# A change to a kernel

A Trainium2 kernel in Tile. Each change is traced through the code before it is run; then its result is given, and at the end why.

## The inputs

The reference program's inputs, by name, type and shape:

~~~text
x: float32 [16, 48, 48, 96]
L0_conv_in_proj_w: float32 [384, 96]
L0_conv_conv_w: float32 [3, 3, 1, 192]
L0_conv_conv_b: float32 [192]
L0_conv_x_proj_w: float32 [4, 38, 192]
L0_conv_dt_proj_w: float32 [4, 192, 6]
L0_conv_dt_proj_b: float32 [4, 192]
L0_conv_A_log: float32 [4, 192, 16]
L0_conv_Ds: float32 [4, 192]
L0_conv_out_proj_w: float32 [96, 192]
L0_conv_e1_w: float32 [384, 192]
L0_conv_e1_b: float32 [384]
L0_conv_bn1_g: float32 [384]
L0_conv_bn1_b: float32 [384]
L0_conv_bn1_m: float32 [384]
L0_conv_bn1_v: float32 [384]
L0_conv_e2_w: float32 [3, 3, 1, 384]
L0_conv_e2_b: float32 [384]
L0_conv_bn2_g: float32 [384]
L0_conv_bn2_b: float32 [384]
L0_conv_bn2_m: float32 [384]
L0_conv_bn2_v: float32 [384]
L0_conv_e3_w: float32 [96, 384]
L0_conv_e3_b: float32 [96]
L0_conv_se1_w: float32 [48, 96]
L0_conv_se1_b: float32 [48]
L0_conv_se2_w: float32 [96, 48]
L0_conv_se2_b: float32 [96]
L0_ffn_W1: float32 [384, 96]
L0_ffn_b1: float32 [384]
L0_ffn_W2: float32 [96, 384]
L0_ffn_b2: float32 [96]
L1_conv_in_proj_w: float32 [384, 96]
L1_conv_conv_w: float32 [192, 1, 3, 3]
L1_conv_conv_b: float32 [192]
L1_conv_x_proj_w: float32 [4, 38, 192]
L1_conv_dt_proj_w: float32 [4, 192, 6]
L1_conv_dt_proj_b: float32 [4, 192]
L1_conv_A_logs: float32 [768, 16]
L1_conv_Ds: float32 [768]
L1_conv_out_norm_g: float32 [192]
L1_conv_out_norm_b: float32 [192]
L1_conv_out_proj_w: float32 [96, 192]
L1_ffn_W1: float32 [384, 96]
L1_ffn_b1: float32 [384]
L1_ffn_W2: float32 [96, 384]
L1_ffn_b2: float32 [96]
~~~

## The kernel

This version passes the check below.

~~~python
import collections
import inspect
import itertools
from contextlib import ExitStack
import numpy as np
import concourse.bass as bass
import concourse.tile as tile
from concourse import mybir
from concourse._compat import with_exitstack
from concourse.masks import make_identity
F32 = mybir.dt.float32
F16 = mybir.dt.float16
F8 = mybir.dt.float8e5
AF = mybir.ActivationFunctionType
ALU = mybir.AluOpType
AX = mybir.AxisListType
NB = 16
HW = 48
L = HW * HW
DM = 96
DI = 192
NS = 16
DR = 6
NT = L // 128
HID = 384
PW = HW + 2
SUB = 384
CH = 2 * SUB
NCH = L // CH
ND = 32
NG = 4
GROUPS = NS // NG
STEPS = 2 * NCH * 12 * GROUPS
SPARE = 1.0
_P = np.arange(128)
KK = np.stack([np.zeros(128, int), (_P >= 64).astype(int), np.ones(128, int)])
DD = np.stack([_P, 128 + _P % 64, _P])
DB = 128 + _P % 64
class Pack:
    def __init__(self):
        self.at, self.n, self.parts = {}, 0, []
    def add(self, name, a):
        a = np.asarray(a)
        a = a.reshape(a.shape[0], -1)
        self.at[name] = (self.n, a.shape[1], a.shape[0])
        self.n += a.shape[1]
        self.parts.append(a)
    def array(self):
        out = np.zeros((128, self.n), np.float32)
        for (at, width, rows), a in zip(self.at.values(), self.parts):
            out[:rows, at : at + width] = a
        return out
def pack_scan(pk, t, in_proj_w, conv_w, conv_b, x_proj_w, dt_proj_w, dt_proj_b, a_log, ds, out_w):
    wt = in_proj_w.T
    pk.add(t + "wxa", wt[:, :128])
    pk.add(t + "wxb", wt[:, DB])
    pk.add(t + "wza", wt[:, DI : DI + 128])
    pk.add(t + "wzb", wt[:, DI + 128 :])
    pairs = np.zeros((128, 6), np.float32)
    pairs[:64, :3], pairs[64:, :3], pairs[:64, 3:] = conv_w[128:, 0::3], conv_w[128:, 1::3], conv_w[128:, 2::3]
    pk.add(t + "cw", np.concatenate([conv_w[:128], pairs], 1))
    pk.add(t + "cb", np.stack([conv_b[:128], conv_b[DB]], 1))
    wbc = np.zeros((128, 3, 4, NS, 2), np.float32)
    wdt = np.zeros((128, 3, 4, DR), np.float32)
    dtw = np.zeros((4, DR, 2, 3, 128), np.float32)
    vec = np.zeros((128, 2, 3), np.float32)
    dsv = np.zeros((128, 2, 3), np.float32)
    al = np.zeros((ND, NG, 2, 3, 4, GROUPS), np.float32)
    for pair in range(2):
        for j in range(3):
            k = 2 * pair + KK[j]
            rows = x_proj_w[k, :, DD[j]]
            for kk in range(2):
                on = KK[j] == kk
                wdt[on, j, 2 * pair + kk] = rows[on, :DR]
                wbc[on, j, 2 * pair + kk, :, 0] = rows[on, DR : DR + NS]
                wbc[on, j, 2 * pair + kk, :, 1] = rows[on, DR + NS :]
                dtw[2 * pair + kk, :, pair, j, on] = dt_proj_w[k, DD[j]][on]
            vec[:, pair, j] = dt_proj_b[k, DD[j]]
            dsv[:, pair, j] = ds[k, DD[j]]
            rates = a_log[k, DD[j]].reshape(4, ND, GROUPS, NG)
            al[:, :, pair, j] = rates.transpose(1, 3, 0, 2)
    pk.add(t + "wbc", wbc)
    pk.add(t + "wdt", wdt)
    pk.add(t + "dtw", dtw.reshape(4 * DR, -1))
    pk.add(t + "dtb", vec)
    pk.add(t + "ds", dsv)
    pk.add(t + "al", al.reshape(128, -1))
    pk.add(t + "owa", out_w.T[:128])
    pk.add(t + "owb", out_w.T[128:])
def cols(v, n=3):
    return np.asarray(v).reshape(n, 128).T
def folds():
    return np.repeat(np.eye(ND, dtype=np.float32), NG, 0)
def sub(ap):
    return ap.rearrange("p (q f) -> p q f", f=SUB)
def img(ap, w=HW):
    return ap.rearrange("p (h w) -> p h w", w=w)
def swapped(ap):
    return ap.rearrange("p (w h) -> p h w", h=HW)
NQ = L // SUB
PQ = SUB // HW
TQ = SUB // 128
class Net:
    def __init__(self, ctx, tc, wpack, at, b2, ffw):
        self.tc, self.nc = tc, tc.nc
        nc = self.nc
        pool = lambda name, **kw: ctx.enter_context(tc.tile_pool(name=name, **kw))
        self.const = pool("const", bufs=1)
        self.dram = pool("dram", bufs=1, space=bass.MemoryType.DRAM)
        self.small = pool("small", bufs=2)
        self.sw = pool("sw", bufs=2)
        self.ps = pool("ps", bufs=2, space=bass.MemoryType.PSUM)
        self.psy = pool("psy", bufs=1, space=bass.MemoryType.PSUM)
        self.big = pool("big", bufs=6)
        self.one = pool("one", bufs=1)
        self.work = pool("work", bufs=2)
        self.pq = pool("pq", bufs=2, space=bass.MemoryType.PSUM)
        self.w = self.const.tile([128, wpack.shape[1]], F32, name="wpack_sb")
        self.at = at
        half = wpack.shape[1] // 2
        nc.sync.dma_start(self.w[:, :half], wpack[:, :half])
        nc.scalar.dma_start(self.w[:, half:], wpack[:, half:])
        self.ident = self.const.tile([128, 128], F32, name="ident")
        make_identity(nc, self.ident)
        self.ones = self.const.tile([128, 1], F32, name="ones")
        nc.vector.memset(self.ones, 1.0)
        self.centre = self.const.tile([128, 4, DI], F32, name="centre")
        nc.vector.memset(self.centre, -1.0 / DI)
        nc.vector.memset(self.centre[64:, 1, :], 0.0)
        nc.vector.memset(self.centre[:64, 2, :], 0.0)
        for k, n, at in ((0, slice(0, 128), 0), (1, slice(0, 64), 128), (2, slice(64, 128), 128), (3, slice(0, 128), 0)):
            c = self.centre[n, k, at : at + n.stop - n.start]
            nc.vector.tensor_tensor(c, c, self.ident[n, n], ALU.add)
        self.ident16 = self.const.tile([128, 128], F16, name="ident16")
        nc.vector.tensor_copy(self.ident16, self.ident)
        self.ones16 = self.const.tile([128, 128], F16, name="ones16")
        nc.vector.memset(self.ones16, 0.0)
        nc.vector.memset(self.ones16[:1, :], 1.0)
        self.eps = {}
        for e in (1e-6, 1e-5):
            self.eps[e] = self.const.tile([128, 1], F32, name=f"eps{len(self.eps)}")
            nc.vector.memset(self.eps[e], e)
        self.a, self.skip = {}, {}
        for t in ("l0", "l1"):
            a = self.const.tile([128, 2 * 12 * GROUPS], F32, name=t + "_a")
            nc.scalar.activation(a, self.get(t + "al"), AF.Exp)
            nc.vector.tensor_scalar_mul(a, a, -1.0)
            self.a[t] = a
            d = self.small.tile([128, 3], F32, name="dsum")
            dv = self.get(t + "ds")
            nc.vector.tensor_tensor(d, dv[:, 0:3], dv[:, 3:6], ALU.add)
            self.skip[t] = self.const.tile([128, 3, 128], F32, name=t + "_skip")
            for j in range(3):
                nc.vector.tensor_scalar_mul(self.skip[t][:, j, :], self.ident, d[:, j : j + 1])
        self.bn = {}
        for t, bias in (("bn1", "e1b"), ("bn2", "e2b")):
            s = self.const.tile([128, 3], F32, name=t + "_s")
            nc.scalar.activation(s, self.get(t + "v"), AF.Sqrt, bias=self.eps[1e-5])
            nc.vector.reciprocal(s, s)
            nc.vector.tensor_tensor(s, s, self.get(t + "g"), ALU.mult)
            b = self.const.tile([128, 3], F32, name=t + "_b")
            nc.vector.tensor_tensor(b, self.get(bias), self.get(t + "m"), ALU.subtract)
            nc.vector.tensor_tensor(b, b, s, ALU.mult)
            nc.vector.tensor_tensor(b, b, self.get(t + "b"), ALU.add)
            self.bn[t] = (s, b)
        self.ow1 = {}
        for v, name in (("g", "ong"), ("b", "onb")):
            for i, half in enumerate("ab"):
                n = (128, 64)[i]
                o = self.const.tile([n, DM], F32, name=f"ow{half}{v}")
                nc.vector.tensor_scalar_mul(o, self.get("l1ow" + half), self.get(name)[:n, i : i + 1])
                self.ow1[v, half] = o
        self.ff = {}
        for i, t in enumerate(("l0", "l1")):
            st = self.bigt([128, HID + 3 * DM], "st")
            nc.sync.dma_start(st, ffw[:, i])
            w8 = self.const.tile([128, HID + 3 * DM], F8, name=t + "_w8")
            nc.vector.tensor_copy(w8, st, saturate=False)
            b8 = self.small.tile([128, 3], F8, name="b8")
            nc.vector.tensor_copy(b8, self.get(t + "b1"), saturate=False)
            b1 = self.const.tile([128, 3], F32, name=t + "_b1")
            nc.vector.tensor_copy(b1, b8)
            b2s = self.small.tile([128, DM], F32, name="b2s")
            nc.scalar.dma_start(b2s, b2[i : i + 1, :].broadcast_to([128, DM]))
            b28 = self.small.tile([128, DM], F8, name="b28")
            nc.vector.tensor_copy(b28, b2s, saturate=False)
            b2q = self.const.tile([128, TQ * DM], F16, name=t + "_b2")
            for k in range(TQ):
                nc.vector.tensor_copy(b2q[:, k * DM : (k + 1) * DM], b28)
            self.ff[t] = (w8, b1, b2q)
        self.taps = {}
        twice = self.small.tile([128, 128], F32, name="twice")
        for i in range(2):
            nc.vector.tensor_tensor(
                twice[:, 64 * i : 64 * i + 64], self.ident[:, :64], self.ident[:, 64:], ALU.add
            )
        for name, w, at, of, n in (
            ("l0a", "l0cw", 0, self.ident, 9),
            ("l0b", "l0cw", 9, twice, 6),
            ("l1a", "l1cw", 0, self.ident, 9),
            ("l1b", "l1cw", 9, twice, 6),
            ("e0", "e2w", 0, self.ident, 9),
            ("e1", "e2w", 9, self.ident, 9),
            ("e2", "e2w", 18, self.ident, 9),
        ):
            dg = self.one.tile([128, 9, 128], F32, name="dg")
            nc.vector.memset(dg, 0.0)
            for k in range(n):
                nc.vector.tensor_scalar_mul(dg[:, k, :], of, self.get(w)[:, at + k : at + k + 1])
            d = self.dram.tile([128, 9 * 128], F32, name="taps_" + name)
            nc.sync.dma_start(d, dg.rearrange("p k m -> p (k m)"))
            self.taps[name] = d
        self.load = {"gp": 0.0, "ve": 0.0}
        self.s = []
        for i in range(2):
            d = lambda name, shape: self.dram.tile(shape, F32, name=f"{name}_{i}")
            self.s.append(
                {
                    "x": d("x", [128, NT * DM]),
                    "xt": d("xt", [DM, L]),
                    "u": [d(f"u{j}", [128, L]) for j in range(3)],
                    "y": [d(f"y{j}", [128, L]) for j in range(3)],
                    "bc": d("bc", [4 * NS, NCH * 2 * CH]),
                    "dd": {(p, j): d(f"dd{p}{j}", [128, NCH * 2 * CH]) for p in range(2) for j in range(3)},
                }
            )
    def get(self, name):
        at, width, rows = self.at[name]
        return self.w[:rows, at : at + width]
    def bigt(self, shape, name, dt=F32):
        return self.big.tile(shape, dt, name=name, tag="big")
    def pst(self, name="pst"):
        return self.pq.tile([128, 512], F32, name=name, tag="pq")
    def piped(self, n, weight, *stages, by=2):
        vals = [None] * n
        n2 = n // by
        assert n2 * by == n
        for t in range(n2 + len(stages) - 1):
            for k in reversed(range(len(stages))):
                for q in range(by * (t - k), by * (t - k + 1)) if 0 <= t - k < n2 else ():
                    vals[q] = stages[k](q, vals[q])
            yield weight
    def columns(self, weight, put, *terms, by=2):
        nc = self.nc
        def product(q, _):
            o = self.pst()
            for k, (w, y) in enumerate(terms):
                y = y(q) if callable(y) else img(y[:, q * SUB : (q + 1) * SUB])
                nc.tensor.matmul(
                    img(o[: w.shape[1], :SUB]), lhsT=w, rhs=y, start=(k == 0), stop=(k == len(terms) - 1)
                )
            return o
        yield from self.piped(NQ, weight, product, put, by=by)
    def gp(self, us):
        self.load["gp"] += us
    def ve(self, us):
        self.load["ve"] += us
    def norm(self, x, eps):
        nc = self.nc
        m = self.small.tile([128, NT], F32, name="m")
        nc.vector.tensor_reduce(m, x, AX.X, ALU.add)
        nc.vector.tensor_scalar_mul(m, m, -1.0 / DM)
        self.ve(2.4)
        yield 1
        xm = self.bigt([128, NT, DM], "xm")
        for i in range(NT):
            nc.scalar.activation(xm[:, i, :], x[:, i, :], AF.Identity, bias=m[:, i : i + 1])
            if i % 3 == 2:
                yield 0.8
        sq = self.bigt([128, NT, DM], "sq")
        for i in range(2):
            at = slice(i * NT // 2, (i + 1) * NT // 2)
            nc.scalar.activation(sq[:, at], xm[:, at], AF.Square)
            yield 0.8
        s = self.small.tile([128, NT], F32, name="s")
        nc.vector.tensor_reduce(s, sq, AX.X, ALU.add)
        self.ve(2)
        yield 1
        nc.scalar.activation(s, s, AF.Sqrt, bias=self.eps[eps], scale=1.0 / DM)
        yield 1.5
        r = self.small.tile([128, NT], F32, name="r")
        nc.vector.reciprocal(r, s)
        yield 1
        for i in range(NT):
            nc.scalar.activation(xm[:, i, :], xm[:, i, :], AF.Identity, scale=r[:, i : i + 1])
            if i % 3 == 2:
                yield 0.8
        return xm
    def channels_first(self, xn, dt, name):
        nc = self.nc
        xt = self.bigt([DM, L], name, dt)
        def turned(q, _):
            p = self.pst()
            for i in range(TQ):
                nc.tensor.transpose(p[:DM, i * 128 : (i + 1) * 128], xn[:, TQ * q + i, :], self.ident)
            return p
        def put(q, p):
            out = xt[:, q * SUB : (q + 1) * SUB]
            if dt == F32:
                nc.scalar.copy(out, p[:DM, :SUB])
            else:
                nc.scalar.activation(out, p[:DM, :SUB], AF.Identity, saturate=False)
        yield from self.piped(NQ, 0.9, turned, put)
        return xt
    def padded(self, name):
        nc = self.nc
        p = self.bigt([128, PW * PW], name)
        nc.gpsimd.memset(p[:, : PW + 1], 0.0)
        sides = p[:, PW - 2 : PW - 2 + PW * (PW - 1)].rearrange("p (r w) -> p r w", w=PW)
        nc.gpsimd.memset(sides[:, :, 0:3], 0.0)
        nc.gpsimd.memset(p[:, PW * (PW - 1) :], 0.0)
        return p
    def inside(self, p, q, x=1):
        return img(p, PW)[:, 1 + PQ * q : 1 + PQ + PQ * q, x : x + HW]
    def diagonals(self, name):
        dg = self.one.tile([128, 9, 128], F32, name="dg")
        self.nc.sync.dma_start(dg.rearrange("p k m -> p (k m)"), self.taps[name])
        return dg
    def conv(self, p, dg, put, half=False):
        nc = self.nc
        if half:
            taps = [(k, 0, 128) for k in range(3)] + [(k, 2, 64) for k in range(3)]
        else:
            taps = [(*divmod(k, 3), 128) for k in range(9)]
        last = None
        for q in range(NQ):
            o = self.pst()
            for k, (i, j, n) in enumerate(taps):
                nc.tensor.matmul(
                    img(o[:, :SUB]),
                    lhsT=dg[:n, k, :],
                    rhs=img(p[:n], PW)[:, PQ * q + i : PQ * q + i + PQ, j : j + HW],
                    start=(k == 0),
                    stop=(k == len(taps) - 1),
                )
                if k == 2 and last is not None:
                    put(q - 1, last)
                if k % 3 == 2:
                    yield 0.95
            last = o
        yield 0.5
        put(NQ - 1, last)
        yield 0.8
    def before(self, t, s, x):
        nc = self.nc
        xn = yield from self.norm(x, 1e-6)
        xt = yield from self.channels_first(xn, F32, "xt")
        nc.sync.dma_start(s["xt"], xt)
        u = [None] * 3
        cb = self.get(t + "cb")
        for name, half in (("wxa", "a"), ("wxb", "b")):
            dg = self.diagonals(t + half)
            p = self.padded(name)
            def pixels(q, o):
                if half == "a":
                    nc.scalar.copy(self.inside(p, q), img(o[:, :SUB]))
                else:
                    nc.scalar.copy(self.inside(p[:64], q), img(o[:64, :SUB]))
                    nc.scalar.copy(self.inside(p[64:], q, 0), img(o[64:, :SUB]))
            yield from self.columns(0.9 if half == "a" else 1.2, pixels, (self.get(t + name), xt))
            if half == "a":
                u[0] = self.bigt([128, L], "u0")
                def put(q, o):
                    nc.scalar.activation(
                        u[0][:, q * SUB : (q + 1) * SUB], o[:, :SUB], AF.Identity, bias=cb[:, 0:1]
                    )
                yield from self.conv(p, dg, put)
                nc.scalar.activation(u[0], u[0], AF.Silu)
                yield 2
                nc.sync.dma_start(s["u"][0], u[0])
                u[2] = self.bigt([128, L], "u2")
                for i in range(3):
                    at = slice(i * HW // 3, (i + 1) * HW // 3)
                    nc.scalar.copy(swapped(u[2])[:, at], img(u[0])[:, at])
                    yield 1
                nc.sync.dma_start(s["u"][2], u[2])
            else:
                u[1] = self.bigt([128, L], "u1")
                def put(q, o):
                    nc.scalar.activation(
                        u[1][:64, q * SUB : (q + 1) * SUB], o[:64, :SUB], AF.Identity, bias=cb[:64, 1:2]
                    )
                    nc.scalar.activation(
                        swapped(u[1][64:])[:, PQ * q : PQ * q + PQ, :],
                        img(o[64:, :SUB]),
                        AF.Identity,
                        bias=cb[64:, 1:2],
                    )
                yield from self.conv(p, dg, put, True)
                nc.scalar.activation(u[1], u[1], AF.Silu)
                yield 2
                nc.sync.dma_start(s["u"][1], u[1])
        wbc = self.get(t + "wbc").rearrange("p (j m) -> p j m", j=3)
        wdt = self.get(t + "wdt").rearrange("p (j m) -> p j m", j=3)
        dts = self.bigt([4 * DR, L], "dts")
        def put(q, o):
            nc.scalar.copy(dts[:, q * SUB : (q + 1) * SUB], o[: 4 * DR, :SUB])
        yield from self.columns(1, put, *((wdt[:, j, :], u[j]) for j in range(3)), by=1)
        rows = {}
        def put(q, o):
            c, half = divmod(q, 2)
            if half == 0:
                rows[c] = self.work.tile([128, CH], F32, name="row", tag="w3")
            nc.scalar.copy(rows[c][:, half * SUB : (half + 1) * SUB], o[:, :SUB])
            if half == 1:
                to = s["bc"].rearrange("r (c w f) -> r c w f", c=NCH, w=2)[:, c]
                nc.sync.dma_start(to, rows[c])
        yield from self.columns(1, put, *((wbc[:, j, :], u[j]) for j in range(3)), by=1)
        dtw = self.get(t + "dtw").rearrange("p (a m) -> p a m", m=128)
        def inputs(pair, j, dl):
            to = s["dd"][pair, j].rearrange("p (c w f) -> p c w f", c=NCH, w=2)
            for c in range(NCH):
                du = self.work.tile([128, CH], F32, name="du", tag="w3")
                cs = slice(c * CH, (c + 1) * CH)
                nc.gpsimd.tensor_tensor(du, dl[:, cs], u[j][:, cs], ALU.mult)
                self.gp(1.82)
                if c == 0:
                    nc.sync.dma_start(to[:, :, 0, :], dl.rearrange("p (c f) -> p c f", c=NCH))
                nc.sync.dma_start(to[:, c, 1, :], du)
                yield
        beside = iter(())
        for pair in range(2):
            for j in range(3):
                col = 3 * pair + j
                dl = self.bigt([128, L], "dl")
                def put(q, o):
                    nc.scalar.activation(
                        dl[:, q * SUB : (q + 1) * SUB],
                        o[:, :SUB],
                        AF.Identity,
                        bias=self.get(t + "dtb")[:, col : col + 1],
                    )
                for w in self.columns(1, put, (dtw[:, col, :], dts)):
                    next(beside, None)
                    yield w
                nc.scalar.activation(dl, dl, AF.Softplus)
                yield 2
                beside = inputs(pair, j, dl)
        for _ in beside:
            yield 1.3
    def scans(self, phases):
        nc, tc = self.nc, self.tc
        steps = []
        for f, (t, s, _, _) in enumerate(phases):
            for pair in range(2):
                for c in range(NCH) if pair == 0 else reversed(range(NCH)):
                    for j in range(3):
                        for i in range(0, 4, 2):
                            for g in range(GROUPS):
                                steps += [(f, t, s, pair, c, j, i + k, g) for k in range(2)]
        rates = {t: a.rearrange("p (a b i g) -> p a b i g", a=2, b=3, i=4) for t, a in self.a.items()}
        todo = [work for _, _, work, _ in phases]
        total = [w for _, _, _, w in phases]
        given = [0.0] * len(phases)
        ds, bcs, firsts, cur, pys, hcs = {}, {}, {}, {}, {}, {}
        folds, done = collections.deque(), []
        kept = {"carry": None, "before": None, "here": True}
        def ready(f):
            assert f == 0 or todo[f - 1] is None, "what a scan reads is not written yet"
        def load_d(tile):
            f, t, s, pair, c, j, i, g = steps[tile // 2 * 2 * GROUPS + tile % 2]
            ready(f)
            d = self.sw.tile([128, 2, CH], F32, name="d", bufs=4)
            rows = s["dd"][pair, j][32 * i : 32 * i + 32, c * 2 * CH : (c + 1) * 2 * CH]
            nc.sync.dma_start(d.rearrange("p w f -> p (w f)"), rows.unsqueeze(1).broadcast_to([ND, NG, 2 * CH]))
            ds[tile] = d
        def load_bc(block, g):
            f, t, s, pair, c, j, i, _ = steps[block * 6 * GROUPS]
            ready(f)
            b = self.sw.tile([128, 2, CH], F32, name="bc", bufs=6)
            at = (2 * pair + KK[j][32 * i]) * NS + g * NG
            rows = s["bc"][at : at + NG, c * 2 * CH : (c + 1) * 2 * CH]
            nc.sync.dma_start(b.rearrange("p w f -> p (w f)"), rows.unsqueeze(0).broadcast_to([ND, NG, 2 * CH]))
            bcs[block, g] = b
        def load_first(group):
            f, t, s, pair, c, j, i, g = steps[group * 4 * GROUPS]
            ready(f)
            firsts[group] = self.sw.tile([128, CH], F32, name="first", bufs=1)
            nc.sync.dma_start(firsts[group], s["u" if pair == 0 else "y"][j][:, c * CH : (c + 1) * CH])
        def of(n):
            return ds[n // (2 * GROUPS) * 2 + n % 2], bcs[n // (6 * GROUPS), n // 2 % GROUPS]
        def decays(n):
            f, t, s, pair, c, j, i, g = steps[n]
            a = self.ps.tile([128, 2, 512], F32, name="a", tag="ps").rearrange("p q f -> p (q f)")[:, :CH]
            nc.scalar.activation(a, of(n)[0][:, 0, :], AF.Exp, scale=rates[t][:, pair, j, i, g : g + 1])
            cur["a", n] = a
        def added(n):
            d, bc = of(n)
            b = self.sw.tile([128, CH], F32, name="b", bufs=4)
            nc.gpsimd.tensor_tensor(b, d[:, 1, :], bc[:, 0, :], ALU.mult)
            cur["b", n] = b
        def folded(n, hcs):
            f, t, s, pair, c, j, i, g = steps[n]
            group = n // (4 * GROUPS)
            if (i, g) == (0, 0):
                py = self.psy.tile([128, 2, 512], F32, name="py")
                pys[group] = py
                first = firsts.pop(group)
                for q in range(2):
                    nc.tensor.matmul(
                        py[:, q, :SUB],
                        lhsT=self.skip[t][:, j, :] if pair == 0 else self.ident,
                        rhs=first[:, q * SUB : (q + 1) * SUB],
                        start=True,
                        stop=False,
                    )
                if (group + 1) * 4 * GROUPS % STEPS:
                    load_first(group + 1)
            py = pys[group]
            for q in range(2):
                for k in range(2):
                    nc.tensor.matmul(
                        py[32 * (i + k) : 32 * (i + k) + 32, q, :SUB],
                        lhsT=self.fold,
                        rhs=hcs[k][:, q * SUB : (q + 1) * SUB],
                        start=False,
                        stop=(g == GROUPS - 1),
                    )
            if (i, g) == (2, GROUPS - 1):
                done.append(group)
        def stored(group):
            f, t, s, pair, c, j, i, g = steps[group * 4 * GROUPS]
            yt = self.sw.tile([128, CH], F32, name="yt", bufs=1)
            nc.scalar.copy(sub(yt), pys.pop(group)[:, :, :SUB])
            nc.sync.dma_start(s["y"][j][:, c * CH : (c + 1) * CH], yt)
        def step(n):
            f, t, s, pair, c, j, i, g = steps[n]
            if (j, i, g) == (0, 0, 0):
                kept["before"] = kept["carry"] if c != (0, NCH - 1)[pair] else None
                kept["carry"] = self.sw.tile([128, 12 * GROUPS], F32, name="carry")
            way = (lambda ap: ap) if pair == 0 else (lambda ap: ap[:, ::-1])
            last = CH - 1 if pair == 0 else 0
            at = (4 * j + i) * GROUPS + g
            start = 0.0 if kept["before"] is None else kept["before"][:, at : at + 1]
            a, b, cc = cur.pop(("a", n)), cur.pop(("b", n)), of(n)[1][:, 1, :]
            load = self.load
            load["gp"] = max(load["gp"], load["ve"] - 4.0)
            here = load["gp"] + 2 * 1.82 > load["ve"] + 1.81 + SPARE
            load["gp"] += 1.82 if here else 2 * 1.82
            load["ve"] += 2.76 if here else 1.81
            h = a if here else self.sw.tile([128, CH], F32, name="h")
            nc.vector.tensor_tensor_scan(way(h), way(a), way(b), start, ALU.mult, ALU.add)
            hc = self.sw.tile([128, CH], F32, name="hc", bufs=4)
            def product():
                (nc.vector if here else nc.gpsimd).tensor_tensor(hc, h, cc, ALU.mult)
            if here:
                product()
                product = None
            if c != (NCH - 1, 0)[pair]:
                nc.scalar.copy(kept["carry"][:, at : at + 1], h[:, last : last + 1])
            hcs[n] = hc
            if n % 2:
                folds.append((n + (1 if here and kept["here"] else 2), n - 1))
            kept["here"] = here
            return product
        blocks, tiles = len(steps) // (6 * GROUPS), len(steps) // GROUPS
        bc_at = collections.defaultdict(list)
        for block in range(blocks):
            for g, slot in enumerate((-16, -16, -6, -4)):
                at = block * 6 * GROUPS
                bc_at[at + (slot if at % STEPS else max(slot, -10))].append((block, g))
        for n in range(-4 * GROUPS - 2, len(steps) + 4):
            for block, g in bc_at.get(n, ()):
                load_bc(block, g)
            if (n + 8) % STEPS == 0 and n + 8 < len(steps):
                load_first((n + 8) // (4 * GROUPS))
            if (n + 2) % (2 * GROUPS) == 0:
                tile = (n + 2) // GROUPS + 2
                for k in range(tile, tile + 2):
                    if 0 <= k < tiles:
                        load_d(k)
            product = step(n) if 0 <= n < len(steps) else None
            if 0 <= n + 2 < len(steps):
                decays(n + 2)
            if 0 <= n + 3 < len(steps):
                added(n + 3)
            if product:
                product()
            if done:
                stored(done.pop())
            while folds and folds[0][0] <= n:
                _, m = folds.popleft()
                folded(m, (hcs.pop(m), hcs.pop(m + 1)))
            if 0 <= n < len(steps):
                f = n // STEPS
                share = (n % STEPS + 1 - START) / (END - START)
                here = 0
                while todo[f] is not None and (share >= 1 or given[f] < total[f] * share - (here > 0)):
                    w = next(todo[f], None)
                    if w is None:
                        todo[f] = None
                    else:
                        given[f] += w
                        here += w
    def loaded_y(self, s):
        y = []
        for j in range(3):
            y.append(self.bigt([128, L], f"y{j}"))
            self.nc.sync.dma_start(y[j], s["y"][j])
        same = lambda yj: lambda q: img(yj[:, q * SUB : (q + 1) * SUB])
        turned = lambda yj: lambda q: swapped(yj)[:, q * PQ : (q + 1) * PQ]
        return y, same(y[0]), same(y[1]), turned(y[1]), turned(y[2])
    def merge(self, s):
        nc = self.nc
        y, y0, y1, y1t, y2t = self.loaded_y(s)
        yield 2
        def put(q, o):
            nc.scalar.copy(y[0][:, q * SUB : (q + 1) * SUB], o[:, :SUB])
        yield from self.columns(1.2, put, (self.ident, y0), (self.ident, y2t))
        def put(q, o):
            nc.scalar.copy(y[1][:64, q * SUB : (q + 1) * SUB], o[:64, :SUB])
        yield from self.columns(1.2, put, (self.ident[:, :64], y1), (self.ident[:, 64:], y1t))
        return y[0], y[1][:64]
    def gate(self, t, s, ya, yb):
        nc = self.nc
        xt = self.bigt([DM, L], "xt")
        nc.sync.dma_start(xt, s["xt"])
        yield 1
        z = []
        for name, n in (("wza", 128), ("wzb", 64)):
            zi = self.bigt([n, L], name)
            z.append(zi)
            def put(q, o):
                nc.scalar.copy(zi[:, q * SUB : (q + 1) * SUB], o[:n, :SUB])
            yield from self.columns(0.9, put, (self.get(t + name), xt))
        for zi in z:
            nc.scalar.activation(zi, zi, AF.Silu)
        yield 3
        for c in range(NCH):
            for zi, y in zip(z, (ya, yb)):
                cs = slice(c * CH, (c + 1) * CH)
                nc.gpsimd.tensor_tensor(y[:, cs], y[:, cs], zi[:, cs], ALU.mult)
                self.gp(1.82)
                yield 1
        return z
    def branch(self, ya, yb):
        nc = self.nc
        s1, b1 = self.bn["bn1"]
        s2, b2 = self.bn["bn2"]
        t2 = self.bigt([DM, L], "t2")
        for m in range(3):
            dg = self.diagonals(f"e{m}")
            p = self.padded("e1")
            def pixels(q, o):
                nc.scalar.activation(
                    self.inside(p, q), img(o[:, :SUB]), AF.Relu, bias=b1[:, m : m + 1], scale=s1[:, m : m + 1]
                )
            ms = slice(m * 128, (m + 1) * 128)
            yield from self.columns(1.2, pixels, (self.get("e1a")[:, ms], ya), (self.get("e1c")[:, ms], yb))
            full = self.bigt([128, L], "tm")
            def put(q, o):
                nc.scalar.activation(
                    full[:, q * SUB : (q + 1) * SUB],
                    o[:, :SUB],
                    AF.Relu,
                    bias=b2[:, m : m + 1],
                    scale=s2[:, m : m + 1],
                )
            yield from self.conv(p, dg, put)
            def put(q, o):
                cs = slice(q * SUB, (q + 1) * SUB)
                if m == 0:
                    nc.scalar.activation(t2[:, cs], o[:DM, :SUB], AF.Identity, bias=self.get("e3b"))
                else:
                    nc.scalar.copy(t2[:, cs], o[:DM, :SUB])
            terms = [(self.get("e3w")[:, m * DM : (m + 1) * DM], full)]
            if m > 0:
                terms.append((self.ident[:DM, :DM], t2))
            yield from self.columns(0.9 if m == 0 else 1.2, put, *terms)
        mean = self.small.tile([DM, 1], F32, name="mean")
        nc.vector.tensor_reduce(mean, t2, AX.X, ALU.add)
        nc.vector.tensor_scalar_mul(mean, mean, 1.0 / L)
        self.ve(2.7)
        yield 1.5
        o = self.pst()
        nc.tensor.matmul(o[:48, :1], lhsT=self.get("se1w"), rhs=mean, start=True, stop=True)
        yield 1
        s48 = self.small.tile([48, 1], F32, name="s48")
        nc.scalar.activation(s48, o[:48, :1], AF.Relu, bias=self.get("se1b"))
        yield 1
        o = self.pst()
        nc.tensor.matmul(o[:DM, :1], lhsT=self.get("se2w"), rhs=s48, start=True, stop=True)
        yield 1
        s96 = self.small.tile([DM, 1], F32, name="s96")
        nc.scalar.activation(s96, o[:DM, :1], AF.Sigmoid, bias=self.get("se2b"))
        yield 1.5
        dg = self.small.tile([DM, DM], F32, name="dg96")
        nc.vector.tensor_scalar_mul(dg, self.ident[:DM, :DM], s96)
        yield 1
        return t2, dg
    def products(self, o, q, terms, start):
        for i in range(TQ):
            at = (TQ * q + i) * 128
            for k, (y, w) in enumerate(terms):
                self.nc.tensor.matmul(
                    o[:, i * DM : (i + 1) * DM],
                    lhsT=y[:, at : at + 128],
                    rhs=w,
                    start=start and k == 0,
                    stop=k == len(terms) - 1 and (start or i == TQ - 1),
                )
    def rows(self, x, q):
        return x[:, TQ * q : TQ * (q + 1), :].rearrange("p s c -> p (s c)")
    def add_out(self, x, terms, scaled=(), scale=None):
        nc = self.nc
        def first(q, _):
            o = self.pst()
            self.products(o, q, scaled, True)
            return o
        def times(q, o):
            y = self.work.tile([128, TQ * DM], F32, name="y2", tag="w1")
            for i in range(TQ):
                at, cs = TQ * q + i, slice(i * DM, (i + 1) * DM)
                nc.scalar.activation(y[:, cs], o[:, cs], AF.Identity, scale=scale[:, at : at + 1])
            return y
        def second(q, y):
            o = self.pst()
            for k, yk in enumerate([self.rows(x, q)] + ([] if y is None else [y])):
                nc.tensor.matmul(o[:, : TQ * DM], lhsT=self.ident, rhs=yk, start=k == 0, stop=False)
            self.products(o, q, terms, False)
            return o
        def put(q, o):
            nc.scalar.copy(self.rows(x, q), o[:, : TQ * DM])
        yield from self.piped(NQ, 1.2, *([first, times] if scaled else []), second, put, by=1)
    def centred(self, s):
        nc = self.nc
        y, *parts = self.loaded_y(s)
        sqa, sqb = (self.bigt([n, L], "sq") for n in (128, 64))
        yield 2
        def put(n, into, sq):
            def put(q, o):
                cs = slice(q * SUB, (q + 1) * SUB)
                nc.scalar.activation(sq[:, cs], o[:n, :SUB], AF.Square)
                nc.scalar.copy(into[:n, cs], o[:n, :SUB])
            return put
        halves = [
            self.columns(1.2, put(n, into, sq), *((self.centre[:, k, at : at + n], p) for k, p in enumerate(parts)), by=1)
            for n, into, sq, at in ((128, y[0], sqa, 0), (64, y[1], sqb, 128))
        ]
        for a, b in zip(*halves):
            yield a + b
        ya, yb = y[0], y[1][:64]
        o = self.pst()
        for i in range(NT):
            for k, sq in enumerate((sqa, sqb)):
                nc.tensor.matmul(
                    o[:, i : i + 1],
                    lhsT=sq[:, i * 128 : (i + 1) * 128],
                    rhs=self.ones[: sq.shape[0], :],
                    start=(k == 0),
                    stop=(k == 1),
                )
            if i % 3 == 2:
                yield 0.8
        yield 0.5
        r = self.small.tile([128, NT], F32, name="rt")
        nc.scalar.activation(r, o[:, :NT], AF.Sqrt, bias=self.eps[1e-5], scale=1.0 / DI)
        yield 1.5
        nc.vector.reciprocal(r, r)
        return ya, yb, r
    def feed_forward(self, t, x):
        nc = self.nc
        w8, b1, b2 = self.ff[t]
        xn = yield from self.norm(x, 1e-5)
        xq = yield from self.channels_first(xn, F8, "xq")
        hq = self.bigt([128, 3, L], "hq", F8)
        h1 = {}
        def hidden(n, _):
            q, m = divmod(n, 3)
            o = self.pst()
            nc.tensor.matmul(
                o[:, :SUB],
                lhsT=w8[:DM, m * 128 : (m + 1) * 128],
                rhs=xq[:, q * SUB : (q + 1) * SUB],
                start=True,
                stop=True,
            )
            return o
        def rounded(n, o):
            q, m = divmod(n, 3)
            if m == 0:
                h1[q] = self.work.tile([128, 3, SUB], F16, name="h1", tag="w3")
            nc.scalar.copy(h1[q][:, m, :], o[:, :SUB])
            nc.scalar.activation(h1[q][:, m, :], h1[q][:, m, :], AF.Relu, bias=b1[:, m : m + 1])
        def packed(n, _):
            q, m = divmod(n, 3)
            if m == 2:
                nc.vector.tensor_copy(hq[:, :, q * SUB : (q + 1) * SUB], h1[q], saturate=False)
                self.ve(1)
        yield from self.piped(3 * NQ, 0.8, hidden, rounded, packed, by=1)
        def product(q, _):
            o = self.pst()
            for i in range(TQ):
                at = (TQ * q + i) * 128
                for m in range(3):
                    nc.tensor.matmul(
                        o[:, i * DM : (i + 1) * DM],
                        lhsT=hq[:, m, at : at + 128],
                        rhs=w8[:, HID + m * DM : HID + (m + 1) * DM],
                        start=(m == 0),
                        stop=(m == 2),
                    )
            return o
        y1 = self.bigt([128, NT, DM], "y1", F16)
        def half(q, o):
            nc.scalar.copy(self.rows(y1, q), o[:, : TQ * DM])
        yield from self.piped(NQ, 1, product, half)
        def biased(q, _):
            o = self.pst()
            nc.tensor.matmul(o[:, : TQ * DM], lhsT=self.ident16, rhs=self.rows(y1, q), start=True, stop=False)
            nc.tensor.matmul(o[:, : TQ * DM], lhsT=self.ones16, rhs=b2, start=False, stop=True)
            return o
        yield from self.piped(NQ, 0.9, biased, half)
        def added(q, _):
            o = self.pst()
            nc.tensor.matmul(o[:, : TQ * DM], lhsT=self.ident, rhs=self.rows(x, q), start=True, stop=False)
            nc.tensor.matmul(o[:, : TQ * DM], lhsT=self.ident16, rhs=self.rows(y1, q), start=False, stop=True)
            return o
        def put(q, o):
            nc.scalar.copy(self.rows(x, q), o[:, : TQ * DM])
        yield from self.piped(NQ, 0.9, added, put)
    def tokens(self, src):
        x = self.bigt([128, NT, DM], "xs")
        self.nc.sync.dma_start(x, src)
        return x
    def first(self, i, src):
        x = self.tokens(src)
        yield 4
        yield from self.before("l0", self.s[i], x)
    def middle(self, i, src):
        nc, s = self.nc, self.s[i]
        ya, yb = yield from self.merge(s)
        yield from self.gate("l0", s, ya, yb)
        t2, dg = yield from self.branch(ya, yb)
        x = self.tokens(src)
        yield 4
        yield from self.add_out(x, [(ya, self.get("l0owa")), (yb, self.get("l0owb")), (t2, dg)])
        yield from self.feed_forward("l0", x)
        nc.sync.dma_start(s["x"], x.rearrange("p s c -> p (s c)"))
        yield from self.before("l1", s, x)
    def final(self, i, out):
        nc, s = self.nc, self.s[i]
        ya, yb, r = yield from self.centred(s)
        za, zb = yield from self.gate("l1", s, ya, yb)
        x = self.tokens(s["x"].rearrange("p (s c) -> p s c", c=DM))
        yield 4
        yield from self.add_out(
            x,
            [(za, self.ow1["b", "a"]), (zb, self.ow1["b", "b"])],
            [(ya, self.ow1["g", "a"]), (yb, self.ow1["g", "b"])],
            r,
        )
        yield from self.feed_forward("l1", x)
        nc.sync.dma_start(out, x)
WORK = {"first": 123.7, "middle": 297.2, "final": 104.1}
START, END = 4, 276
@with_exitstack
def metaformer_kernel(ctx: ExitStack, tc: tile.TileContext, x, wpack, at, b2, ffw, fold, out):
    nc = tc.nc
    net = Net(ctx, tc, wpack, at, b2, ffw)
    net.fold = net.const.tile([128, ND], F32, name="fold_sb")
    nc.scalar.dma_start(net.fold, fold)
    image = lambda ap, m: ap[m].rearrange("(s p) c -> p s c", p=128)
    first = lambda m: (net.first(m % 2, image(x, m)), WORK["first"])
    middle = lambda m: (net.middle(m % 2, image(x, m)), WORK["middle"])
    final = lambda m: (net.final(m % 2, image(out, m)), WORK["final"])
    phases = []
    def phase(t, m, *work):
        gens = [g for g, _ in work]
        phases.append((t, net.s[m % 2], itertools.chain(*gens), sum(w for _, w in work)))
    for m in range(0, NB, 2):
        phase("l0", m, *([final(m - 1)] if m else []), first(m + 1))
        phase("l0", m + 1, middle(m))
        phase("l1", m, middle(m + 1))
        phase("l1", m + 1, final(m), *([first(m + 2)] if m + 2 < NB else []))
    with tc.manual_schedule():
        for _ in first(0)[0]:
            pass
        net.scans(phases)
        for _ in final(NB - 1)[0]:
            pass
def packed(i):
    pk = Pack()
    for t, cw, al, ds in (
        ("l0", i["L0_conv_conv_w"].reshape(9, DI).T, "A_log", "Ds"),
        ("l1", i["L1_conv_conv_w"].reshape(DI, 9), "A_logs", "Ds"),
    ):
        g = lambda n: i[f"L{t[1]}_conv_{n}"]
        pack_scan(
            pk,
            t,
            g("in_proj_w"),
            cw,
            g("conv_b"),
            g("x_proj_w"),
            g("dt_proj_w"),
            g("dt_proj_b"),
            g(al).reshape(4, DI, NS),
            g(ds).reshape(4, DI),
            g("out_proj_w"),
        )
        pk.add(t + "b1", cols(i[f"L{t[1]}_ffn_b1"]))
    g = lambda n: i[f"L0_conv_{n}"]
    for t in ("bn1", "bn2"):
        for v in "gbmv":
            pk.add(t + v, cols(g(f"{t}_{v}")))
    pk.add("e1b", cols(g("e1_b")))
    pk.add("e2b", cols(g("e2_b")))
    pk.add("e1a", g("e1_w").T[:128])
    pk.add("e1c", g("e1_w").T[128:])
    pk.add("e2w", g("e2_w").reshape(9, 3, 128).transpose(2, 1, 0))
    pk.add("e3w", g("e3_w").T.reshape(3, 128, DM).transpose(1, 0, 2))
    pk.add("e3b", g("e3_b")[:, None])
    pk.add("se1w", g("se1_w").T)
    pk.add("se1b", g("se1_b")[:, None])
    pk.add("se2w", g("se2_w").T)
    pk.add("se2b", g("se2_b")[:, None])
    for n in ("g", "b"):
        v = i[f"L1_conv_out_norm_{n}"]
        pk.add("on" + n, np.stack([v[:128], np.concatenate([v[128:], np.zeros(64, np.float32)])], 1))
    ffw = np.zeros((128, 2, HID + 3 * DM), np.float32)
    for k in range(2):
        ffw[:DM, k, :HID] = i[f"L{k}_ffn_W1"].T
        ffw[:, k, HID:] = i[f"L{k}_ffn_W2"].T.reshape(3, 128, DM).transpose(1, 0, 2).reshape(128, 3 * DM)
    b2 = np.stack([i["L0_ffn_b2"], i["L1_ffn_b2"]])
    return pk, ffw, b2
def kernel(**inputs):
    import concourse.bacc as bacc
    from concourse.bass_utils import run_bass_kernel_spmd
    i = {k: np.asarray(v) for k, v in inputs.items()}
    pk, ffw, b2 = packed(i)
    x = np.ascontiguousarray(i["x"]).reshape(NB, L, DM)
    arrays = {
        "in_x_dram": x,
        "in_wpack_dram": pk.array(),
        "in_b2_dram": b2,
        "in_ffw_dram": ffw,
        "in_fold_dram": folds(),
    }
    nc = bacc.Bacc("TRN2", target_bir_lowering=False, num_devices=1)
    ap = {
        n: nc.dram_tensor(n, a.shape, mybir.dt.from_np(a.dtype), kind="ExternalInput").ap()
        for n, a in arrays.items()
    }
    out = nc.dram_tensor("out_0_dram", (NB, L, DM), F32, kind="ExternalOutput").ap()
    with tile.TileContext(nc) as tc:
        metaformer_kernel(
            tc,
            ap["in_x_dram"],
            ap["in_wpack_dram"],
            pk.at,
            ap["in_b2_dram"],
            ap["in_ffw_dram"],
            ap["in_fold_dram"],
            out,
        )
    r = run_bass_kernel_spmd(nc, [arrays], core_ids=[0])
    return r.results[0]["out_0_dram"].reshape(NB, HW, HW, DM)
~~~

## The check

Each version is built for the chip and then run in the instruction-level simulator with its race detector on. The run must end, and the outputs must be finite and agree with the reference within bounds. A version can fail by a data race, a semaphore race, a deadlock, NaN or inf, wrong values, a read of memory that it has not written, or a refusal by the build. The simulator fills memory that was never written with NaN and refuses most reads of bytes that still belong to an earlier tile. Tile gives a tile its slot at its first write; tiles of one tag take their slots in the order in which the code first writes them, while other ready work may be reordered; a deadlock over slots is found when the kernel is built. The race detector takes semaphore waits and drains, with what follows from them, as order. Queue order serves between TensorE's matmuls and transposes, except in the row-tile case below; on another engine it does not order a compute instruction's write after an earlier compute instruction's read, whatever the distance. It also counts as data races, when nothing orders them, two engines on one PSUM bank and 32-partition quadrant, reads included; two matmuls from different row tiles of one tiling mode into one bank and quadrant; and two Pool instructions in which different Q7 cores both read or both write the same 16 partitions, the cores being counted from each operand's start partition. A wait on an engine's compute instruction covers its earlier compute instructions. Most reads of SBUF or PSUM bytes last written under another tensor's name are refused, padding included.

## Change 1, to the kernel above

~~~diff
--- before.py
+++ after.py
@@ -125,11 +125,9 @@
         make_identity(nc, self.ident)
         self.ones = self.const.tile([128, 1], F32, name="ones")
         nc.vector.memset(self.ones, 1.0)
-        self.centre = self.const.tile([128, 4, DI], F32, name="centre")
+        self.centre = self.const.tile([128, 3, DI], F32, name="centre")
         nc.vector.memset(self.centre, -1.0 / DI)
-        nc.vector.memset(self.centre[64:, 1, :], 0.0)
-        nc.vector.memset(self.centre[:64, 2, :], 0.0)
-        for k, n, at in ((0, slice(0, 128), 0), (1, slice(0, 64), 128), (2, slice(64, 128), 128), (3, slice(0, 128), 0)):
+        for k, n, at in ((0, slice(0, 128), 0), (1, slice(0, 64), 128), (1, slice(64, 128), 128), (2, slice(0, 128), 0)):
             c = self.centre[n, k, at : at + n.stop - n.start]
             nc.vector.tensor_tensor(c, c, self.ident[n, n], ALU.add)
         self.ident16 = self.const.tile([128, 128], F16, name="ident16")
@@ -181,16 +179,16 @@
             nc.vector.tensor_copy(b8, self.get(t + "b1"), saturate=False)
             b1 = self.const.tile([128, 3], F32, name=t + "_b1")
             nc.vector.tensor_copy(b1, b8)
-            b2s = self.small.tile([128, DM], F32, name="b2s")
+            b2s = self.bigt([128, DM], "b2s")
             nc.scalar.dma_start(b2s, b2[i : i + 1, :].broadcast_to([128, DM]))
-            b28 = self.small.tile([128, DM], F8, name="b28")
+            b28 = self.bigt([128, DM], "b28", F8)
             nc.vector.tensor_copy(b28, b2s, saturate=False)
             b2q = self.const.tile([128, TQ * DM], F16, name=t + "_b2")
             for k in range(TQ):
                 nc.vector.tensor_copy(b2q[:, k * DM : (k + 1) * DM], b28)
             self.ff[t] = (w8, b1, b2q)
         self.taps = {}
-        twice = self.small.tile([128, 128], F32, name="twice")
+        twice = self.bigt([128, 128], "twice")
         for i in range(2):
             nc.vector.tensor_tensor(
                 twice[:, 64 * i : 64 * i + 64], self.ident[:, :64], self.ident[:, 64:], ALU.add
@@ -434,7 +432,8 @@
                 for w in self.columns(1, put, (dtw[:, col, :], dts)):
                     next(beside, None)
                     yield w
-                nc.scalar.activation(dl, dl, AF.Softplus)
+                nc.scalar.activation(dl, dl, AF.Exp)
+                nc.scalar.activation(dl, dl, AF.Ln, bias=1.0)
                 yield 2
                 beside = inputs(pair, j, dl)
         for _ in beside:
@@ -541,7 +540,7 @@
             load["ve"] += 2.76 if here else 1.81
             h = a if here else self.sw.tile([128, CH], F32, name="h")
             nc.vector.tensor_tensor_scan(way(h), way(a), way(b), start, ALU.mult, ALU.add)
-            hc = self.sw.tile([128, CH], F32, name="hc", bufs=4)
+            hc = self.sw.tile([128, CH], F32, name="hc", bufs=6)
             def product():
                 (nc.vector if here else nc.gpsimd).tensor_tensor(hc, h, cc, ALU.mult)
             if here:
@@ -551,7 +550,7 @@
                 nc.scalar.copy(kept["carry"][:, at : at + 1], h[:, last : last + 1])
             hcs[n] = hc
             if n % 2:
-                folds.append((n + (1 if here and kept["here"] else 2), n - 1))
+                folds.append((n + (3 if not here else 1 if kept["here"] else 2), n - 1))
             kept["here"] = here
             return product
         blocks, tiles = len(steps) // (6 * GROUPS), len(steps) // GROUPS
@@ -570,18 +569,6 @@
                 for k in range(tile, tile + 2):
                     if 0 <= k < tiles:
                         load_d(k)
-            product = step(n) if 0 <= n < len(steps) else None
-            if 0 <= n + 2 < len(steps):
-                decays(n + 2)
-            if 0 <= n + 3 < len(steps):
-                added(n + 3)
-            if product:
-                product()
-            if done:
-                stored(done.pop())
-            while folds and folds[0][0] <= n:
-                _, m = folds.popleft()
-                folded(m, (hcs.pop(m), hcs.pop(m + 1)))
             if 0 <= n < len(steps):
                 f = n // STEPS
                 share = (n % STEPS + 1 - START) / (END - START)
@@ -593,6 +580,18 @@
                     else:
                         given[f] += w
                         here += w
+            product = step(n) if 0 <= n < len(steps) else None
+            if 0 <= n + 2 < len(steps):
+                decays(n + 2)
+            if 0 <= n + 3 < len(steps):
+                added(n + 3)
+            if product:
+                product()
+            while folds and folds[0][0] <= n:
+                _, m = folds.popleft()
+                folded(m, (hcs.pop(m), hcs.pop(m + 1)))
+            if done:
+                stored(done.pop())
     def loaded_y(self, s):
         y = []
         for j in range(3):
@@ -725,7 +724,10 @@
         yield from self.piped(NQ, 1.2, *([first, times] if scaled else []), second, put, by=1)
     def centred(self, s):
         nc = self.nc
-        y, *parts = self.loaded_y(s)
+        y, y0, y1, y1t, y2t = self.loaded_y(s)
+        both, low, high = slice(0, 128), slice(0, 64), slice(64, 128)
+        parts = (both, 0, y0), (low, 1, y1), (both, 2, y2t), (high, 1, y1t)
+        part = lambda p, rows: lambda q: p(q)[rows]
         sqa, sqb = (self.bigt([n, L], "sq") for n in (128, 64))
         yield 2
         def put(n, into, sq):
@@ -735,7 +737,7 @@
                 nc.scalar.copy(into[:n, cs], o[:n, :SUB])
             return put
         halves = [
-            self.columns(1.2, put(n, into, sq), *((self.centre[:, k, at : at + n], p) for k, p in enumerate(parts)), by=1)
+            self.columns(1.2, put(n, into, sq), *((self.centre[rows, k, at : at + n], part(p, rows)) for rows, k, p in parts), by=1)
             for n, into, sq, at in ((128, y[0], sqa, 0), (64, y[1], sqb, 128))
         ]
         for a, b in zip(*halves):
~~~

### Trace

1. The hunks, in order.
 - `centre`: 4 planes become 3, both halves of channels 128–191 share plane 1, and the two zero memsets go.
 - `b2s`, `b28`, `twice`: moved from pool `small` to tag `big` (6 slots).
 - Softplus becomes in-place Exp, then Ln with `bias=1.0`.
 - `hc`: 4 to 6 slots.
 - Fold delay: 3 when the odd step is not `here`, else 1 or 2.
 - Main loop: background work now precedes `step(n)`, and the fold loop now precedes `stored`. This touches tag `py` (1 slot, 2 banks).
 - `centred`: the y1 terms become 64-row matmuls, ordered low, both, high.

2. `centre`. Plane 1 rows 0–63 and 64–127 each get the identity at columns 128–191. The terms are y0 with plane 0, y1 rows 0–63 with plane 1, y2t with plane 2, and y1t rows 64–127 with plane 1. The old zero rows contributed nothing, so the sums agree. The first memset still writes all three planes before any read.

3. Do the 64-row matmuls collide as row tiles? Low (rows 0–63) and high (rows 64–127) write one bank and the same quadrants, which is the hazard the Trainium skill's PSUM page gives for different row tiles of one tiling mode. The order in `parts` is `(both, 0, y0), (low, 1, y1), (both, 2, y2t), (high, 1, y1t)`. A full 128-row matmul lies between low and high and is not another tile of the same mode, so queue order runs low, both, high. The next group in that bank follows the ACT read in `put`. Operand slices match: `p(q)[rows]` and `centre[rows, ...]` start on the same partition. This closes, with some dependence on how the detector treats the middle matmul.

4. The `big` tag. The setup writes st, b2s, b28, st, b2s, b28, twice: seven tiles on six slots. `twice` needs a freed slot, and the first st's last read is the earlier `tensor_copy(w8, st...)`. No later setup tile needs a seventh live slot.

5. Space, in bytes per partition, rounded to 32.
 - const: wpack is 5248 columns, 20992. With ident 512, centre 2304, ident16 and ones16 512, a 768, skip 3072, ow 1536, w8 1344, b2 1152, fold 128 and small entries 288, the sum is 32608.
 - small: 928 × 2 = 1856.
 - sw: d 24576, bc 36864, first 3072, b 12288, yt 3072, carry 384, h 6144, hc 18432; sum 104832.
 - big: 10016 × 6 = 60096. one: 4608. work: 6144 + 2304 = 8448.
 - Total 212448 against about 208 KiB. It fits by about 400 bytes.

6. Softplus. ln(1 + e^x) is the same function. Both ACT instructions work on `dl` in place, and Tile orders them. An immediate bias is allowed by the Trainium skill's ScalarE page. Overflow of the Exp itself would need inputs near 88, which the printed lines do not suggest.

7. `hc` slots. A pair (m, m+1) is folded at latest at iteration m+4, when hc m..m+4 exist: five tiles on six slots. The tile for m+6 reuses m's slot after that fold was issued. This closes.

8. Background moved earlier in the iteration. It starts at n % 288 = 4, since share is 0 at 3. The last fold of a phase comes at latest at 287 + 3, that is n % 288 = 2, with `stored` in the same iteration. The y rows are therefore stored before `loaded_y`. Work ends at 275, before the loads at 278 and 280. The last iteration, len+3, covers the last fold at len+2.

9. `py` has one slot: `self.psy = pool("psy", bufs=1, ...)`. Can the first fold of group G+1 be issued before `stored(G)`? In the old order, a group's last fold came at n+1 or n+2, and `stored` ran at the head of the next iteration's fold part. The next pair's fold came no earlier than n+3, so `stored` always led.
 In the new code, with n the last odd step of group G and not `here`, the entry is due at n+3. The next pair is appended at n+2; if n+1 and n+2 are both `here`, it is due at (n+2)+1 = n+3 too. The loop `while folds and folds[0][0] <= n:` then pops both in iteration n+3. The first appends to `done`. The second has (i, g) == (0, 0) and writes a new `py`. Only afterwards does `if done: stored(done.pop())` issue the copy that reads the old `py`.

10. Does that pattern occur at a group end? Let D = gp − ve. The test `load["gp"] + 2 * 1.82 > load["ve"] + 1.81 + SPARE` is D > −0.83. A `here` step gives D −0.94; a step not `here` gives D +1.83. From D in about (−1.72, −0.83], one step not `here` gives up to 1.0 and, except in a narrow band, is followed by two `here` steps. The typical cycle is thus N, H, H with drift −0.05, occasionally N, H.
 First trips: `first(0)` leaves gp = 18 × 1.82 = 32.76 and ve = 4.4, so D = 28.36 and the first steps are all `here`. The norm of `first(1)` takes a further 2.4 (near n = 12) and 2.0 (near n = 28). Taking the latter at 28, the steps not `here` are 28, 30, 33, 36, ..., 45, 47, 50, 53, ..., 95.
 At n = 95, D is −1.63, then 0.20, so 96 and 97 are `here`. Step 95 ends group 5 (16 steps a group), so both folds fall due at 98.
 With 18 group ends a phase, 32 phases and a cycle of nearly 3 against 16, some group end must meet N, H, H.

11. What follows from the collision? The scans run under `tc.manual_schedule()`, so the code's order is kept. The new `py` needs its slot at its first matmul. The old tile still has an accessor, `nc.scalar.copy(sub(yt), pys.pop(group)...)`, later in the order, so its slot cannot be released. The matmul waits for a release that stands behind it, and the pool has no second slot: a deadlock over slots, found at build.

12. Weighing. The 64-row matmuls and the margin of about 400 bytes close on the printed lines. The swapped `stored` and fold loop, combined with the delay of 3, puts a one-slot tile's next write before its predecessor's last read. It depends on host-side arithmetic fixed at trace time, not on timing. The forecast is a deadlock at build over the `py` slot.

Verdict before the run: it deadlocks (chance of passing: 5 in 100).

### Result

The version failed with a data race.

~~~text
PsumBankConflict: PSUM bank conflict (core 0): PE WRITE(pst_13915) and the earlier PE WRITE(pst_13915) both use PSUM bank 6, partitions 0-31, and nothing orders them: the earlier instruction is PE instruction #3676 and engine PE is only synchronized with PE instructions through #3666. PSUM collision: two Tensor Engine matmuls from different row tiles (stationary operands at SBUF partitions 0 and 64, tiling mode 64x128) write the same PSUM bank quadrant (partitions 0-127 and 0-127) without ordering. The PE array runs different row tiles of one tiling mode concurrently; on trn2 this is NRT error 1004 (PSUM_COLLISION) at 4 or more fp32 columns per matmul and silently wrong sums at 1-2 columns.
Prior Instruction I-13917 :  PE Matmult wait:S[DMAHW5_49]>=1296 out=[dt.float32@pst_13915_set:[[512, 128], [1, 384]]] in=[dt.float32@y1_13884_set:[[2304, 64], [1, 384]], dt.float32@centre_94_set+192:[[576, 64], [1, 128]]] start_tensor_calc=False stop_tensor_calc=False tile_size=(64, 128) tile_position=(0, 0) 
Current Instruction I-13919 :  PE Matmult out=[dt.float32@pst_13915_set:[[512, 128], [1, 384]]] in=[dt.float32@y1_13884_set+147456:[[2304, 64], [1, 8], [48, 48]], dt.float32@centre_94_set+37056:[[576, 64], [1, 128]]] start_tensor_calc=False stop_tensor_calc=True tile_size=(64, 128) tile_position=(64, 0)  update:S[PE_49]+=4
~~~

## Trying a fix

Both named writes are matmuls of one accumulation group in `centred`, into `pst_13915`. I-13917 is the low term: 64 rows of `y1`, `centre` offset 192 (plane 1), tile position (0, 0). I-13919 is the high term: `y1` offset 147456 = 64 * 2304, `centre` offset 37056 = 64 * 576 + 192, tile position (64, 0). The change's `parts` line puts the full-height `y2t` matmul between them, but PE is synchronized only through #3666, and that matmul is no wait. Step 3 wrongly let it serve as order. A repair can remove the second row tile. The old planes 0 and 3 were equal, so one plane can serve `y0` and `y2t`, leaving two zero-masked planes for full-height `y1` terms. Four planes would add 768 bytes against step 5's spare of about 400.

~~~diff
--- before.py
+++ after.py
@@ -128,5 +128,7 @@
         self.centre = self.const.tile([128, 3, DI], F32, name="centre")
         nc.vector.memset(self.centre, -1.0 / DI)
-        for k, n, at in ((0, slice(0, 128), 0), (1, slice(0, 64), 128), (1, slice(64, 128), 128), (2, slice(0, 128), 0)):
+        nc.vector.memset(self.centre[64:, 1, :], 0.0)
+        nc.vector.memset(self.centre[:64, 2, :], 0.0)
+        for k, n, at in ((0, slice(0, 128), 0), (1, slice(0, 64), 128), (2, slice(64, 128), 128)):
             c = self.centre[n, k, at : at + n.stop - n.start]
             nc.vector.tensor_tensor(c, c, self.ident[n, n], ALU.add)
@@ -726,7 +728,5 @@
         nc = self.nc
         y, y0, y1, y1t, y2t = self.loaded_y(s)
-        both, low, high = slice(0, 128), slice(0, 64), slice(64, 128)
-        parts = (both, 0, y0), (low, 1, y1), (both, 2, y2t), (high, 1, y1t)
-        part = lambda p, rows: lambda q: p(q)[rows]
+        parts = (0, y0), (1, y1), (2, y1t), (0, y2t)
         sqa, sqb = (self.bigt([n, L], "sq") for n in (128, 64))
         yield 2
@@ -738,5 +738,5 @@
             return put
         halves = [
-            self.columns(1.2, put(n, into, sq), *((self.centre[rows, k, at : at + n], part(p, rows)) for rows, k, p in parts), by=1)
+            self.columns(1.2, put(n, into, sq), *((self.centre[:, k, at : at + n], p) for k, p in parts), by=1)
             for n, into, sq, at in ((128, y[0], sqa, 0), (64, y[1], sqb, 128))
         ]
~~~

All four matmuls of each centring group now use 128 rows, so no two row tiles meet and queue order serves. The masked halves add zero, giving the original sum. `centre` keeps three planes and the space total stands. The step 11 deadlock did not stop the build: the ACT copy can pass the waiting PE matmul, since nothing it needs stands behind that matmul. The remaining risk is a fault in the later phases, which the stopped run had not reached. Chance of passing: 90 in 100.

The patched version passed the check.

The run confirms that with full-height matmuls in `centred` the row-tile conflict is gone and no later fault stood behind it; the patched version was not run on a chip. The patch cures the fault. It keeps three planes of `centre`, and gives up the 64-row operands and the removal of the two zero memsets. No other printed accumulation group mixes stationary operands at partitions 0 and 64.

## Why change 1 failed

The deciding rule is in the check and the message: two matmuls from different row tiles of one tiling mode that write one bank and quadrant need ordering beyond queue order. Before the change the zero rows of `centre` let every term use all 128 rows, so the group had no row tiles.

For two row tiles colliding, the Trainium skill's PSUM page reports real `PSUM_COLLISION` errors on trn2, with silently wrong sums at 1–2 columns. Whether a full-array matmul between them keeps them apart on a chip was not tested here, so the harm on a chip is unclear.

The trace in hindsight. Step 3 named the right pair, then closed it on the ground that an intervening full tile orders the two. The check excepts row tiles from queue order, and nothing printed gives such a matmul that power; the step's own closing words, "some dependence on how the detector treats the middle matmul", left it open.

Steps 9 and 10 read the order of the code and the due iterations correctly: on the printed lines both folds do fall due at 98. Steps 11 and 12 were false, and step 12 also repeated step 3's error by letting the 64-row matmuls close. The failing version was built and ran, and the patched version keeps the fold loop before `stored` and passed. Step 11 took code order as a chain of waits, and claimed without support that `tc.manual_schedule()` makes it one. The new `py` matmul waits on PE; `nc.scalar.copy(sub(yt), ...)` is on ScalarE and needs only the old group's folds and the free slot of `yt`, so no printed wait closes a cycle. The space sum of step 5, 212448, recounts correctly, and the patch leaves it as it was.

To carry over. When matmuls use fewer than 128 contraction rows, in one accumulation group or in several, check whether two from different row tiles of one tiling mode, such as partitions 0 and 64 here, write the same PSUM bank and quadrant with nothing but queue order between them. Under this check a full-row matmul between them is not an ordering.
